# A change to a kernel

A Trainium2 kernel in Tile. Each change is traced through the code before it is run; then its result is given, and at the end why.

## The reference

~~~python
import numpy as np
import jax
import jax.numpy as jnp
def _softmax(x, axis=-1):
    return jax.nn.softmax(x, axis=axis)
def _gelu(x):
    return jax.nn.gelu(x, approximate=True)
def _silu(x):
    return jax.nn.silu(x)
def _sigmoid(x):
    return jax.nn.sigmoid(x)
def _layernorm(x, axis=-1, eps=1e-05):
    m = jnp.mean(x, axis=axis, keepdims=True)
    v = jnp.var(x, axis=axis, keepdims=True)
    return (x - m) / jnp.sqrt(v + eps)
def _scatter_add(tgt, idx, src, axis=0):
    return tgt.at[idx].add(src)
def _segment_sum(src, seg, n):
    return jax.ops.segment_sum(src, seg, n)
kernel_name = 'mk_prb_d1_jaxref_r4_046dae'
def setup_inputs(seed: int=0):
    np.random.seed(seed)
    _w = jnp.asarray
    def _L0_attn_setup():
        import jax, jax.numpy as jnp
        import numpy as np
        D_MODEL = 1024
        N_HEADS = 32
        HEAD_DIM = D_MODEL // N_HEADS
        CLIP_QKV = 8.0
        ALIBI_BIAS_MAX = 8.0
        LN_EPS = 1e-05
        def _alibi_slopes(n_heads: int, bias_max: float) -> jnp.ndarray:
            next_pow2 = 2 ** int(np.ceil(np.log2(n_heads)))
            m = np.arange(1, next_pow2 + 1, dtype=np.float32) * (bias_max / next_pow2)
            slopes = 1.0 / np.power(2.0, m)
            if next_pow2 != n_heads:
                slopes = np.concatenate([slopes[1::2], slopes[::2]])[:n_heads]
            return jnp.asarray(slopes)
        def _layer_norm(x, w, b):
            mu = jnp.mean(x, axis=-1, keepdims=True)
            var = jnp.mean(jnp.square(x - mu), axis=-1, keepdims=True)
            return (x - mu) * jax.lax.rsqrt(var + LN_EPS) * w + b
        key = jax.random.key(seed)
        ks = jax.random.split(key, 3)
        B, S = (1, 512)
        hidden_states = jax.random.normal(ks[0], (B, S, D_MODEL), dtype=jnp.float32)
        Wqkv = jax.random.normal(ks[1], (3 * D_MODEL, D_MODEL), dtype=jnp.float32) * 0.02
        Wout = jax.random.normal(ks[2], (D_MODEL, D_MODEL), dtype=jnp.float32) * 0.02
        return {'hidden_states': hidden_states, 'Wqkv': Wqkv, 'q_ln_w': jnp.ones((D_MODEL,), jnp.float32), 'q_ln_b': jnp.zeros((D_MODEL,), jnp.float32), 'k_ln_w': jnp.ones((D_MODEL,), jnp.float32), 'k_ln_b': jnp.zeros((D_MODEL,), jnp.float32), 'Wout': Wout}
    _L0_attn_in = _L0_attn_setup()
    def _L0_ffn_setup():
        import jax, jax.numpy as jnp
        import numpy as np
        def binarize_weight(W):
            alpha = jnp.mean(jnp.abs(W), axis=tuple(range(1, W.ndim)), keepdims=True)
            return alpha * jnp.sign(W)
        key = jax.random.key(seed)
        k1, k2, k3 = jax.random.split(key, 3)
        B, S, D_IN, D_OUT = (4, 512, 1024, 1024)
        x = jax.random.normal(k1, (B, S, D_IN), dtype=jnp.float32)
        weight_real = jax.random.normal(k2, (D_OUT, D_IN), dtype=jnp.float32)
        bias = jax.random.normal(k3, (D_OUT,), dtype=jnp.float32)
        return {'x': x, 'weight_real': weight_real, 'bias': bias}
    _L0_ffn_in = _L0_ffn_setup()
    _d = {'L0_attn_hidden_states': _L0_attn_in['hidden_states'], 'L0_attn_Wqkv': _L0_attn_in['Wqkv'], 'L0_attn_q_ln_w': _L0_attn_in['q_ln_w'], 'L0_attn_q_ln_b': _L0_attn_in['q_ln_b'], 'L0_attn_k_ln_w': _L0_attn_in['k_ln_w'], 'L0_attn_k_ln_b': _L0_attn_in['k_ln_b'], 'L0_attn_Wout': _L0_attn_in['Wout'], 'L0_ffn_weight_real': _L0_ffn_in['weight_real'], 'L0_ffn_bias': _L0_ffn_in['bias']}
    _x0 = _d['L0_attn_hidden_states']
    _d['L0_attn_hidden_states'] = jax.random.normal(jax.random.fold_in(jax.random.key(seed), 1), (2, 1024, 1024), dtype=_x0.dtype)
    del _x0
    return _d
def reference(L0_attn_hidden_states, L0_attn_Wqkv, L0_attn_q_ln_w, L0_attn_q_ln_b, L0_attn_k_ln_w, L0_attn_k_ln_b, L0_attn_Wout, L0_ffn_weight_real, L0_ffn_bias):
    def _L0_attn_ref(hidden_states, Wqkv, q_ln_w, q_ln_b, k_ln_w, k_ln_b, Wout):
        import jax, jax.numpy as jnp
        import numpy as np
        D_MODEL = 1024
        N_HEADS = 32
        HEAD_DIM = D_MODEL // N_HEADS
        CLIP_QKV = 8.0
        ALIBI_BIAS_MAX = 8.0
        LN_EPS = 1e-05
        def _alibi_slopes(n_heads: int, bias_max: float) -> jnp.ndarray:
            next_pow2 = 2 ** int(np.ceil(np.log2(n_heads)))
            m = np.arange(1, next_pow2 + 1, dtype=np.float32) * (bias_max / next_pow2)
            slopes = 1.0 / np.power(2.0, m)
            if next_pow2 != n_heads:
                slopes = np.concatenate([slopes[1::2], slopes[::2]])[:n_heads]
            return jnp.asarray(slopes)
        def _layer_norm(x, w, b):
            mu = jnp.mean(x, axis=-1, keepdims=True)
            var = jnp.mean(jnp.square(x - mu), axis=-1, keepdims=True)
            return (x - mu) * jax.lax.rsqrt(var + LN_EPS) * w + b
        B, S, _ = hidden_states.shape
        qkv = jnp.einsum('bsd,ed->bse', hidden_states, Wqkv)
        qkv = jnp.clip(qkv, -CLIP_QKV, CLIP_QKV)
        q, k, v = jnp.split(qkv, [D_MODEL, 2 * D_MODEL], axis=-1)
        q = _layer_norm(q, q_ln_w, q_ln_b)
        k = _layer_norm(k, k_ln_w, k_ln_b)
        q = q.reshape(B, S, N_HEADS, HEAD_DIM)
        k = k.reshape(B, S, N_HEADS, HEAD_DIM)
        v = v.reshape(B, S, N_HEADS, HEAD_DIM)
        scale = HEAD_DIM ** (-0.5)
        scores = jnp.einsum('bqhd,bkhd->bhqk', q, k) * scale
        slopes = _alibi_slopes(N_HEADS, ALIBI_BIAS_MAX)
        pos = jnp.arange(S)
        rel = (pos[None, :] - pos[:, None]).astype(jnp.float32)
        scores = scores + slopes[None, :, None, None] * rel[None, None]
        causal = pos[None, :] <= pos[:, None]
        scores = jnp.where(causal[None, None], scores, jnp.float32(-1e+30))
        probs = jax.nn.softmax(scores, axis=-1)
        out = jnp.einsum('bhqk,bkhd->bqhd', probs, v).reshape(B, S, D_MODEL)
        return jnp.einsum('bsd,ed->bse', out, Wout)
    def _L0_ffn_ref(x, weight_real, bias):
        import jax, jax.numpy as jnp
        import numpy as np
        def binarize_weight(W):
            alpha = jnp.mean(jnp.abs(W), axis=tuple(range(1, W.ndim)), keepdims=True)
            return alpha * jnp.sign(W)
        W = binarize_weight(weight_real)
        return jnp.einsum('bsi,oi->bso', x, W) + bias
    x = L0_attn_hidden_states
    xn = _layernorm(x, axis=-1)
    x = x + _L0_attn_ref(xn, L0_attn_Wqkv, L0_attn_q_ln_w, L0_attn_q_ln_b, L0_attn_k_ln_w, L0_attn_k_ln_b, L0_attn_Wout) + _L0_ffn_ref(xn, L0_ffn_weight_real, L0_ffn_bias)
    return x
_drawn_inputs = setup_inputs
def setup_inputs(seed=0):
    import zlib
    import numpy as np
    out = dict(_drawn_inputs(seed))
    spreads = {'L0_attn_q_ln_w': (1.0, 0.6),
     'L0_attn_q_ln_b': (0.0, 0.8),
     'L0_attn_k_ln_w': (1.0, 0.6),
     'L0_attn_k_ln_b': (0.0, 0.8)}
    factors = {'L0_attn_Wqkv': 8.0, 'L0_attn_Wout': 8.0}
    for name, (base, spread) in spreads.items():
        noise = np.random.default_rng([zlib.crc32(name.encode()), seed]).standard_normal(out[name].shape)
        drawn = base * np.exp(spread * noise) if base else spread * noise
        out[name] = jnp.asarray(drawn.astype(out[name].dtype))
    for name, factor in factors.items():
        out[name] = (out[name] * factor).astype(out[name].dtype)
    return out
~~~

## The kernel

This version passes the check below.

~~~python
from contextlib import ExitStack
import concourse.bass as bass
import concourse.tile as tile
from concourse import mybir
from concourse.masks import make_identity
from concourse._compat import with_exitstack
FP = mybir.dt.float32
FR = mybir.dt.float32r
BF = mybir.dt.bfloat16
AF = mybir.ActivationFunctionType
ALU = mybir.AluOpType
AX = mybir.AxisListType
N_HEADS = 32
HEAD_DIM = 32
CLIP_QKV = 8.0
ALIBI_BIAS_MAX = 8.0
EPS = 1e-5
MASKED = -3.0e38
LOWEST = -3.4e38
@with_exitstack
def parallel_block_kernel(
    ctx: ExitStack,
    tc: tile.TileContext,
    x: bass.AP,
    wqkv_t: bass.AP,
    q_w: bass.AP,
    q_b: bass.AP,
    k_w: bass.AP,
    k_b: bass.AP,
    wout_t: bass.AP,
    wffn_t: bass.AP,
    bias: bass.AP,
    out: bass.AP,
):
    nc = tc.nc
    B, S, D = x.shape
    P = 128
    NT = S // P
    NC = D // P
    HALF = 512
    NH2 = D // HALF
    G = 4
    NQB = S // HALF
    NQ = HALF // P
    LAG = 9
    RING = 28
    AHEAD, BEHIND = 70, 24
    ONE, SHORT, TURN = 0.915, 1.03, 0.55
    BEFORE = 0.4
    PART, FOLD, SWITCH = 0.95 / 512, 0.3 / 512, 0.1
    QK_SCALE = HEAD_DIM ** (-0.5)
    slopes = [2.0 ** (-(h + 1) * ALIBI_BIAS_MAX / N_HEADS) for h in range(N_HEADS)]
    ctx.enter_context(tc.manual_schedule())
    const = ctx.enter_context(tc.tile_pool(name="const", bufs=1))
    pair_pool = ctx.enter_context(tc.tile_pool(name="pair", bufs=2))
    wpool = ctx.enter_context(tc.tile_pool(name="w", bufs=RING))
    group = ctx.enter_context(tc.tile_pool(name="group", bufs=3))
    work = ctx.enter_context(tc.tile_pool(name="work", bufs=2))
    small = ctx.enter_context(tc.tile_pool(name="small", bufs=4))
    dram = ctx.enter_context(tc.tile_pool(name="dram", bufs=2, space=bass.MemoryType.DRAM))
    ps_s = ctx.enter_context(tc.tile_pool(name="ps_s", bufs=7, space=bass.MemoryType.PSUM))
    ps_o = ctx.enter_context(tc.tile_pool(name="ps_o", bufs=1, space=bass.MemoryType.PSUM))
    nc.scalar.preload_act_table_set("natural_log_exp_and_others")
    ident = const.tile([P, P], FP, tag="ident", name="ident")
    make_identity(nc, ident)
    ident_b = const.tile([P, P], BF, tag="ident_b", name="ident_b")
    nc.vector.tensor_copy(ident_b, ident)
    ones_b = const.tile([P, P], BF, tag="ones_b", name="ones_b")
    nc.vector.memset(ones_b, 1.0)
    ones = const.tile([P, HEAD_DIM], FP, tag="ones", name="ones")
    nc.vector.memset(ones, 1.0)
    mean_w = const.tile([P, P], FP, tag="mean_w", name="mean_w")
    nc.vector.memset(mean_w, 1.0 / D)
    eps_t = const.tile([P, 1], FP, tag="eps", name="eps_t")
    nc.vector.memset(eps_t, EPS)
    NO = NT
    rel = const.tile([P, S], FP, tag="rel", name="rel")
    behind = const.tile([P, P], FP, tag="behind", name="behind")
    pos = const.tile([P, G, NQ], FP, tag="pos", name="pos")
    off = const.tile([P, NO], FP, tag="off", name="off")
    kpos = const.tile([P, N_HEADS, NO], FP, tag="kpos", name="kpos")
    inv_q = const.tile([P, NC], FP, tag="inv_q", name="inv_q")
    lnp = const.tile([P, 4, NC], FP, tag="lnp", name="lnp")
    lnq = const.tile([P, 2, NC], FP, tag="lnq", name="lnq")
    shift_b = const.tile([P, NQ, P], BF, tag="shift", name="shift_b")
    def constants():
        for j, src in enumerate((q_w, q_b, k_w, k_b)):
            nc.sync.dma_start(lnp[:, j, :], src)
        yield 0.0
        nc.gpsimd.iota(
            rel,
            pattern=[[1, S]],
            base=-(S - P),
            channel_multiplier=-1,
            allow_small_or_imprecise_dtypes=True,
        )
        nc.gpsimd.affine_select(
            out=rel,
            in_=rel,
            compare_op=ALU.is_ge,
            fill=MASKED,
            base=S - P,
            pattern=[[-1, S]],
            channel_multiplier=1,
        )
        nc.gpsimd.memset(behind, 0.0)
        nc.gpsimd.affine_select(
            out=behind,
            in_=behind,
            compare_op=ALU.is_ge,
            fill=MASKED,
            base=0,
            pattern=[[1, P]],
            channel_multiplier=-1,
        )
        nc.gpsimd.iota(
            pos,
            pattern=[[0, G], [P, NQ]],
            base=-(HALF // 2),
            channel_multiplier=1,
            allow_small_or_imprecise_dtypes=True,
        )
        nc.gpsimd.iota(
            off,
            pattern=[[P, NO]],
            base=-(NT - NT // NQB) * P - HALF // 2,
            channel_multiplier=1,
            allow_small_or_imprecise_dtypes=True,
        )
        for h in range(N_HEADS):
            if h % 2 == 0:
                yield 0.0
            nc.gpsimd.tensor_scalar(kpos[:, h, :], off, slopes[h], None, ALU.mult)
            r0 = HEAD_DIM * (h % G)
            nc.vector.memset(
                inv_q[r0 : r0 + HEAD_DIM, h // G : h // G + 1], QK_SCALE / slopes[h]
            )
        for j in range(2):
            nc.vector.tensor_tensor(lnq[:, j, :], lnp[:, j, :], inv_q, ALU.mult)
        nc.gpsimd.memset(shift_b, 0.0)
    W = {}
    NI = NC // 2
    ORDER = ("11", "21", "t2", "t3", "t4", "t1", "22")
    kept = {}
    todo = []
    room = [0]
    def half(n):
        return slice(n * HALF, (n + 1) * HALF)
    def plan_load(what, block, c, src):
        def do():
            w = wpool.tile([P, HALF], FP, tag="w", name=f"w_{what}_{block}_{c}")
            nc.sync.dma_start(w, src() if callable(src) else src)
            W[what, block, c] = w
        todo.append((1, do))
    def plan_sum(what, to, a, b, c):
        def do():
            more = W[what, b, c]
            if to == "t3":
                w = W.pop((what, b, c))
            else:
                w = wpool.tile([P, HALF], FP, tag="w", name=f"w_{what}_{to}_{c}")
            eng = nc.vector if what == "k0" else nc.gpsimd
            eng.tensor_tensor(w, W[what, a, c], more, ALU.add)
            W[what, to, c] = w
        cost = int((to, c) != ("t4", 0)) if what == "k0" else 1
        if to == "t3":
            cost = int((what, c) == ("k0", 0))
        todo.append((cost, do))
    def plan_store(what, to, c):
        def do():
            name = f"{what[0]}{to}{c}"
            d = dram.tile([P, HALF], FP, tag=f"w{name}", name=f"wd_{name}", bufs=1)
            nc.gpsimd.dma_start(d, W[what, to, c])
            kept[name] = d
        todo.append((0, do))
    def block_of(src, e0, block):
        r = (int(block[0]) - 1) * HALF
        return src[r : r + HALF, e0 : e0 + D][:, half(int(block[1]) - 1)]
    def plan_again(what, src, e0):
        for block in ORDER:
            for c in range(NI):
                if block[0] == "t":
                    at = lambda name=f"{what[0]}{block}{c}": kept[name]
                else:
                    at = block_of(src, e0, block)[c * P : (c + 1) * P, :]
                plan_load(what, block, c, at)
    later = []
    def plan_first(what, src, e0):
        def put(block, c):
            plan_load(what, block, c, block_of(src, e0, block)[c * P : (c + 1) * P, :])
        start = what == "k0"
        for block in ("11", "21"):
            for c in range(NI):
                put(block, c)
                for _ in range(min(2, len(later))):
                    plan_store(*later.pop(0))
        if start:
            for c in range(NI):
                for block in ("12", "22"):
                    put(block, c)
        for c in range(NI + 2):
            if c < NI and not start:
                for block in ("12", "22"):
                    put(block, c)
            if 0 < c <= NI:
                plan_sum(what, "t1", "11", "12", c - 1)
                plan_sum(what, "t2", "22", "t1", c - 1)
                if not start:
                    plan_sum(what, "t3", "22", "12", c - 1)
            if c > 1:
                for to in ("t1", "t2", "t3"):
                    later.append((what, to, c - 2))
            while later and not start:
                plan_store(*later.pop(0))
        if start:
            for c in range(NI):
                plan_sum(what, "t3", "22", "12", c)
        for c in range(NI + 1):
            if c < NI:
                plan_sum(what, "t4", "21", "t2", c)
            if c > 0:
                later.append((what, "t4", c - 1))
            while later and not start:
                plan_store(*later.pop(0))
    for b in range(B):
        for what, e0 in (("k", D), ("q", 0), ("v", 2 * D)):
            (plan_first if b == 0 else plan_again)(f"{what}{b}", wqkv_t, e0)
    sg = {}
    def plan_signs(n, c):
        def do():
            w = wpool.tile([P, HALF], FP, tag="w", name=f"w_f_{n}_{c}")
            nc.sync.dma_start(w, wffn_t[c * P : (c + 1) * P, half(n)])
            W["f", n, c] = w
            sg[n, c] = wpool.tile([P, HALF], FR, tag="w", name=f"sg_{n}_{c}")
        todo.append((2, do))
    for n in range(NH2):
        for c in range(NC):
            plan_signs(n, c)
    plan_again("o", wout_t, 0)
    def load_weights(count):
        room[0] += count
        while todo and todo[0][0] <= room[0]:
            cost, do = todo.pop(0)
            room[0] -= cost
            do()
    done = set()
    sides = []
    def advance_sides():
        time = 0.0
        for s in list(sides):
            cost = next(s, None)
            if cost is None:
                sides.remove(s)
            else:
                time += cost
        return time
    def io_tile(name):
        return work.tile([P, D], FP, tag="io", name=name, bufs=5)
    def raw_tile(name):
        return work.tile([P, D], FP, tag="raw", name=name, bufs=4)
    def half_tile(name):
        return work.tile([P, HALF], FP, tag="half", name=name, bufs=2)
    def score_bank(name):
        return ps_s.tile([P, HALF], FP, tag="s", name=name)
    def fill_tile(name):
        return score_bank(name)
    def tokens(t):
        return slice(t * P, (t + 1) * P)
    kd, qd, vd, od, xd = ({} for _ in range(5))
    for b in range(B):
        for what, d in (("k", kd), ("q", qd), ("o", od)):
            d[b] = dram.tile([NC, P, S], FP, tag=f"{what}d", name=f"{what}d_{b}")
        for p in range(NT // 2):
            xd[b, p] = dram.tile([P, 8, NI, P], FP, tag=f"xd{p}", name=f"xd_{b}_{p}")
        vd[b] = dram.tile([S, D], FP, tag="vd", name=f"vd_{b}")
    A11, A12, A22, S3, S1, S2, S4 = range(7)
    A21 = S3
    FACTOR = {"11": A11, "21": A12, "t2": S2, "t3": S3, "t4": A22, "t1": S1, "22": S4}
    def pair_tile(name):
        return pair_pool.tile([P, 7, NI, P], FP, tag="pair", name=name)
    def add_up(pr, eng, c0, c1):
        def at(k):
            return pr[:, k, c0:c1, :]
        eng.tensor_tensor(at(S1), at(A21), at(A22), ALU.subtract)
        eng.tensor_tensor(at(S2), at(S1), at(A11), ALU.subtract)
        eng.tensor_tensor(at(S4), at(A12), at(S2), ALU.add)
        eng.tensor_tensor(at(S3), at(A11), at(A21), ALU.subtract)
    def seven(pr, name, what, last, take, blocks=ORDER):
        for block in blocks:
            ps = fill_tile(f"mm_{name}_{block}")
            for c in range(NI):
                nc.tensor.matmul(
                    ps,
                    pr[:, FACTOR[block], c, :],
                    W[what, block, c],
                    start=(c == 0),
                    stop=(c == NI - 1),
                )
                if last:
                    load_weights(1)
                if c < NI - 1:
                    yield ONE
            take(block, ps)
            yield ONE
    def combine(name, ra, rb, ready):
        h = {}
        def plus(dst, ps, other):
            nc.vector.tensor_tensor(dst, ps, other, ALU.add)
        def less(dst, ps, other):
            nc.vector.tensor_tensor(dst, ps, other, ALU.subtract)
        def take(block, ps):
            if block == "11":
                h["u"] = half_tile(f"u_{name}")
                nc.scalar.copy(h["u"], ps)
            elif block == "21":
                plus(ra[:, half(0)], ps, h["u"])
            elif block == "t2":
                plus(h["u"], ps, h["u"])
            elif block == "t3":
                h["u3"] = half_tile(f"u3_{name}")
                plus(h["u3"], ps, h["u"])
            elif block == "t4":
                plus(rb[:, half(0)], ps, h["u3"])
            elif block == "t1":
                less(rb[:, half(1)], ps, h.pop("u3"))
                less(h["u"], ps, h["u"])
                ready(1, rb)
            else:
                plus(ra[:, half(1)], ps, h.pop("u"))
                ready(0, ra)
        return take
    def stats_of(src, what):
        stats = small.tile([P, NH2, 6], FP, tag="stats", name=f"stats_{what}")
        for n in range(NH2):
            nc.vector.bn_stats(stats[:, n, :], src[:, half(n)])
        return stats
    def spread(src, stats, what):
        mv = small.tile([P, 2], FP, tag="mv", name=f"mv_{what}")
        nc.vector.bn_aggr(mv, stats.rearrange("p n s -> p (n s)"))
        rstd = small.tile([P, 1], FP, tag="rstd", name=f"rstd_{what}")
        nc.scalar.activation(rstd, mv[:, 1:2], AF.Ln, bias=eps_t)
        nc.scalar.activation(rstd, rstd, AF.Exp, scale=-0.5)
        yield 0.0
        mean, var = mv[:, 0:1], mv[:, 1:2]
        t = small.tile([P, 1], FP, tag="newton", name=f"newton_{what}")
        nc.vector.tensor_scalar(var, var, EPS, -0.5, ALU.add, ALU.mult)
        nc.vector.scalar_tensor_tensor(t, rstd, var, rstd, ALU.mult, ALU.mult)
        nc.vector.scalar_tensor_tensor(rstd, t, 1.5, rstd, ALU.add, ALU.mult)
        nc.vector.scalar_tensor_tensor(t, mean, -1.0, rstd, ALU.mult, ALU.mult)
        yield 0.0
        nc.scalar.activation(src, src, AF.Identity, bias=t, scale=rstd)
    def transposed(src, c0, what):
        ps = ps_s.tile([P, 4, P], FP, tag="s", name=f"tr_{what}_{c0}")
        for j in range(4):
            nc.tensor.transpose(
                ps[:, j, :], src[:, (c0 + j) * P : (c0 + j + 1) * P], ident
            )
        return ps
    pairs = {}
    xin = {}
    def load_x(b, t):
        xin[b, t] = io_tile(f"x_{b}_{t}")
        nc.sync.dma_start(xin[b, t], x[b, tokens(t), :])
    xn = {}
    def normalize_x(b, t):
        what = f"x{b}_{t}"
        xn[b, t] = xin.pop((b, t))
        yield from spread(xn[b, t], stats_of(xn[b, t], what), what)
    def turn_x(b, t):
        p = t // 2
        if t % 2 == 0:
            pairs[b, p] = pair_tile(f"xT_{b}_{p}")
        pr, d = pairs[b, p], xd[b, p]
        src = xn.pop((b, t))
        for c0, k in ((0, (A11, A21)[t % 2]), (NI, (A12, A22)[t % 2])):
            ps = transposed(src, c0, f"x{b}_{t}")
            nc.scalar.copy(pr[:, k, :, :], ps)
            yield TURN
        if t + 2 < NT:
            load_x(b, t + 2)
        if t % 2 == 0:
            nc.gpsimd.dma_start(d[:, 1:3], pr[:, A11 : A12 + 1])
        else:
            nc.gpsimd.dma_start(d[:, 0], pr[:, A21])
            add_up(pr, nc.vector if (b, p) == (0, 0) else nc.gpsimd, 0, NI)
            done.add(("x", b, p))
            yield 0.0
            nc.gpsimd.dma_start(d[:, 3:], pr[:, A22:])
    def layernorm(b, t):
        yield from normalize_x(b, t)
        for _ in range(3):
            yield 0.0
        yield from turn_x(b, t)
    def load_pair(b, p):
        pairs[b, p] = pair_tile(f"xp_{b}_{p}")
        nc.sync.dma_start(pairs[b, p], xd[b, p][:, 1:])
    def clip(rows):
        nc.vector.tensor_scalar(rows, rows, -CLIP_QKV, CLIP_QKV, ALU.max, ALU.min)
    def to_channels(what, b, t, raw, par, at, d):
        name = f"{what}{b}_{t}"
        yield from spread(raw, stats_of(raw, name), name)
        for _ in range(3):
            yield 0.0
        dst = work.tile([P, NC, P], FP, tag="io", name=f"{what}T_{b}_{t}", bufs=5)
        for c0 in range(0, NC, 4):
            tr = transposed(raw, c0, name)
            for c in range(c0, c0 + 4):
                sc, bi = par[:, at, c : c + 1], par[:, at + 1, c : c + 1]
                nc.scalar.activation(
                    dst[:, c, :], tr[:, c - c0, :], AF.Identity, bias=bi, scale=sc
                )
            yield TURN
        nc.gpsimd.dma_start(d[b][:, :, tokens(t)].rearrange("c p s -> p c s"), dst)
        if t == NT - 2:
            done.add((what, b))
    def projected(what, b, ready):
        if what == "k":
            if b == 0:
                load_x(b, 0)
                load_weights(NI)
                load_x(b, 1)
                load_weights(3 * NI)
                yield from normalize_x(b, 0)
            yield from turn_x(b, 0)
            if b == 0:
                yield from normalize_x(b, 1)
                load_weights(2 * NI)
        for p in range(NT // 2):
            more = p + 1 < NT // 2
            if what == "k" and more:
                if p > 0:
                    sides.append(layernorm(b, 2 * p + 2))
            elif what != "k" and more:
                load_pair(b, p + 1)
            elif what in "kq":
                load_pair(b, 0)
            elif b + 1 == B:
                early.extend((signs(), prepare(*every_tile[0])))
                sides.extend(early)
            name = f"{what}{b}_{p}"
            rows = [raw_tile(f"{what}raw_{b}_{2 * p + i}") for i in range(2)]
            def clipped(i, src, p=p):
                clip(src)
                ready(2 * p + i, src)
            take = combine(name, *rows, clipped)
            pr = pairs[b, p]
            args = pr, name, f"{what}{b}", not more, take
            yield from seven(*args, ORDER[:1])
            if what == "k" and p == 0:
                yield from turn_x(b, 1)
                if b == 0:
                    load_weights(NI)
                sides.append(layernorm(b, 2))
            yield from seven(*args, ORDER[1:2])
            if what == "k" and more:
                sides.append(layernorm(b, 2 * p + 3))
            assert ("x", b, p) in done
            yield from seven(*args, ORDER[2:])
    def keys_or_queries(what, b):
        par, at, d = (lnp, 2, kd) if what == "k" else (lnq, 0, qd)
        if (what, b) == ("q", 1):
            sides.append(output_weights())
        def ready(t, rows):
            sides.append(to_channels(what, b, t, rows, par, at, d))
        return projected(what, b, ready)
    def values(b):
        if b > 0:
            sides.append(residual())
        def ready(t, rows):
            nc.gpsimd.dma_start(vd[b][tokens(t), :], rows)
            if t == NT - 3 and b + 1 < B:
                for i in range(2):
                    load_x(b + 1, i)
                    sides.append(normalize_x(b + 1, i))
            if t == NT - 2:
                done.add(("v", b))
        return projected("v", b, ready)
    early = []
    every_tile = [(b, t) for b in range(B) for t in range(NT)]
    def residual():
        for b, t in every_tile:
            nc.sync.dma_start(out[b, tokens(t), :], x[b, tokens(t), :])
            for _ in range(4):
                yield 0.0
    def output_weights():
        parts = {
            "t1": ("11", "12"),
            "t2": ("22", "11", "12"),
            "t3": ("12", "22"),
            "t4": ("21", "22", "11", "12"),
        }
        full = {}
        for n in range(4):
            for to, of in parts.items():
                if n >= len(of):
                    continue
                src = block_of(wout_t, 0, of[n])
                if n == 0:
                    full[to] = dram.tile([HALF, HALF], FP, tag=f"wo{to}", name=f"wd_o{to}", bufs=1)
                    nc.gpsimd.dma_start(full[to], src)
                else:
                    nc.gpsimd.dma_start(full[to], src, accum_op=ALU.add)
                for _ in range(5):
                    yield 0.0
        for to, w in full.items():
            for c in range(NI):
                kept[f"o{to}{c}"] = w[c * P : (c + 1) * P, :]
    signed = set()
    shared = {}
    def signs():
        ab = pair_tile("alpha_bias").rearrange("p k c q -> p (k c q)")
        shared["alpha"], shared["bias"], total = (
            ab[:, n * D : (n + 1) * D] for n in range(3)
        )
        nc.sync.dma_start(shared["bias"], bias.partition_broadcast(P))
        shared["total"] = total
        order = [(n, c) for n in range(NH2) for c in range(NC)]
        for a, (n, c) in enumerate(order):
            while ("f", *order[min(a + 2, len(order) - 1)]) not in W:
                yield 0.0
            w = W["f", n, c]
            acc = total[:, half(n)]
            if c == 0:
                nc.scalar.activation(acc, w, AF.Abs)
            else:
                size = io_tile(f"absw_{a}")[:, :HALF]
                nc.scalar.activation(size, w, AF.Abs)
                nc.vector.tensor_tensor(acc, acc, size, ALU.add)
            nc.scalar.activation(sg[n, c], w, AF.Sign)
            signed.add((n, c))
            load_weights(1)
            yield 0.0
    def magnitudes():
        for n in range(NH2):
            ps = fill_tile(f"ps_a_{n}")
            nc.tensor.matmul(
                ps, mean_w, shared["total"][:, half(n)], start=True, stop=True
            )
            nc.vector.tensor_copy(shared["alpha"][:, half(n)], ps)
            yield ONE
    split = {}
    def prepare(b, t):
        xt = work.tile([P, NC, P], FP, tag="io", name=f"xt_{b}_{t}", bufs=5)
        d = xd[b, t // 2]
        if t % 2 == 0:
            nc.sync.dma_start(xt.rearrange("p (k c) q -> p k c q", k=2), d[:, 1:3])
        else:
            nc.sync.dma_start(xt[:, :NI], d[:, 0])
            nc.sync.dma_start(xt[:, NI:], d[:, 3])
        yield 0.0
        hl = []
        for c0 in range(0, NC, NI):
            two = raw_tile(f"hl_{b}_{t}_{c0}").rearrange("p (h c q) -> p h c q", h=2, c=NI)
            hl.append(two)
            nc.scalar.copy(two[:, 0].bitcast(FR), xt[:, c0 : c0 + NI, :])
        yield 0.0
        for two, c0 in zip(hl, range(0, NC, NI)):
            nc.vector.tensor_tensor(
                two[:, 1].bitcast(FR), xt[:, c0 : c0 + NI, :], two[:, 0], ALU.subtract
            )
        split[b, t] = hl
        nc.gpsimd.dma_start(out[b, tokens(t), :], shared["bias"], accum_op=ALU.add)
    def binary_linear():
        of_signs, of_first = early
        for a, (b, t) in enumerate(every_tile):
            if a == 0:
                for _ in of_first:
                    pass
            hl = split.pop((b, t))
            last = a + 1 == len(every_tile)
            if last:
                prefetch()
            else:
                sides.append(prepare(*every_tile[a + 1]))
            def put(n, ps, b=b, t=t):
                fo = half_tile(f"fo_{b}_{t}_{n}")
                nc.vector.tensor_tensor(fo, ps, shared["alpha"][:, half(n)], ALU.mult)
                nc.gpsimd.dma_start(out[b, tokens(t), half(n)], fo, accum_op=ALU.add)
            waiting = []
            for n in range(NH2):
                ps = fill_tile(f"mm_f{b}_{t}_{n}")
                for m in range(2 * NC):
                    c = m // 2
                    while (n, c) not in signed:
                        next(of_signs)
                    nc.tensor.matmul(
                        ps,
                        hl[c // NI][:, m % 2, c % NI, :].bitcast(FR),
                        sg[n, c],
                        start=(m == 0),
                        stop=(m == 2 * NC - 1),
                    )
                    if last and m % 2 == 1:
                        load_weights(1)
                    if m % 4 == 3 and m < 2 * NC - 1:
                        yield SHORT
                waiting.append((n, ps))
                if a > 0 or n > 0:
                    if a == 0:
                        yield SHORT
                        yield from magnitudes()
                    for e in waiting:
                        put(*e)
                    waiting = []
                yield SHORT
    blocks = [(b, qb, g) for b in range(B) for qb in range(NQB) for g in range(NC)]
    outputs = [
        (b, qb, p) for b in range(B) for qb in range(NQB) for p in range(NQ // 2)
    ]
    next_out = [0]
    loaded = {}
    def prefetch():
        if next_out[0] == len(outputs):
            return
        b, qb, p = outputs[next_out[0]]
        final = (b, qb) == blocks[-1][:2]
        parts = NI - final
        if ("o", b, qb, NI + parts - 1) not in done:
            return
        next_out[0] += 1
        t = qb * NQ + 2 * p
        pr = pair_tile(f"ot_{b}_{t}")
        for k, c0, n, u in (
            (A11, 0, NI, t),
            (A21, 0, NI, t + 1),
            (A12, NI, parts, t),
            (A22, NI, parts, t + 1),
        ):
            nc.sync.dma_start(
                pr[:, k, :n, :], od[b][c0 : c0 + n, :, tokens(u)].rearrange("c p s -> p c s")
            )
        def sums():
            yield 0.0
            yield 0.0
            add_up(pr, nc.gpsimd, 0, parts)
        sides.append(sums())
        loaded[b, qb, p] = pr, sides[-1]
    def output():
        for e in outputs:
            b, qb, p = e
            t = qb * NQ + 2 * p
            while e not in loaded or ("o", b, qb, NC - 1) not in done:
                prefetch()
                if ("o", b, qb, NC - 1) not in done:
                    yield None
            pr, sums = loaded.pop(e)
            for _ in sums:
                pass
            if (b, qb) == blocks[-1][:2]:
                ot = st["ot", b, qb, NC - 1]
                for k, i in ((A12, 0), (A22, 1)):
                    nc.vector.tensor_copy(pr[:, k, NI - 1, :], ot[:, tokens(2 * p + i)])
                add_up(pr, nc.vector, NI - 1, NI)
            def ready(i, rows, b=b, t=t):
                nc.gpsimd.dma_start(out[b, tokens(t + i), :], rows, accum_op=ALU.add)
            rows = [raw_tile(f"or_{b}_{t + i}") for i in range(2)]
            take = combine(f"o{b}_{t}", *rows, ready)
            mine = next_out[0]
            for cost in seven(pr, f"o{b}_{t}", "o", False, take):
                if next_out[0] == mine:
                    prefetch()
                yield cost
    def pieces():
        for b in range(B):
            yield from keys_or_queries("k", b)
            yield from keys_or_queries("q", b)
            yield from values(b)
        yield from binary_linear()
        yield from output()
    left = {"pieces": pieces(), "time": 0.0, "odd": False}
    def fill(time):
        left["time"] += time
        while left["time"] > 0.0:
            cost = next(left["pieces"], None)
            if cost is None:
                left["time"] = 0.0
                break
            left["odd"] = not left["odd"]
            left["time"] -= cost + (0.0 if left["odd"] else advance_sides())
    def fill_until(what):
        while what not in done:
            left["time"] = 0.0
            fill(0.01)
    st = {}
    def load_keys(b, qb, g):
        q = group.tile([P, HALF], FP, tag="q", name=f"qg_{b}_{qb}_{g}", bufs=5)
        nc.sync.dma_start(q, qd[b][g][:, half(qb)])
        k = []
        for n in range(qb + 1):
            k.append(group.tile([P, HALF], FP, tag="k", name=f"kg_{b}_{qb}_{g}_{n}", bufs=6))
            nc.sync.dma_start(k[n], kd[b][g][:, half(n)])
        st["q", b, qb, g], st["k", b, qb, g] = q, k
    def load_values(b, qb, g):
        v = []
        for n in range(qb + 1):
            v.append(
                group.tile([P, NQ, P], FP, tag="v", name=f"vg_{b}_{qb}_{g}_{n}", bufs=4)
            )
            nc.sync.dma_start(
                v[n],
                vd[b][half(n), g * P : (g + 1) * P].rearrange("(t p) d -> p t d", p=P),
            )
        st["v", b, qb, g] = v
    def open_block(*block):
        st[("mx",) + block] = small.tile(
            [P, G, NQ], FP, tag="mx", name="mx_{}_{}_{}".format(*block), bufs=3
        )
    def first_units(qb):
        units = []
        for i in range(qb * NQ, (qb + 1) * NQ):
            for k0 in range(0, (i + 1) * P, HALF):
                units.append([(i, k0, min(HALF, (i + 1) * P - k0))])
        return paired(units, lambda r: r[2])
    def second_units(qb):
        return paired(
            [[(kt, max(kt * P - qb * HALF, 0))] for kt in range((qb + 1) * NQ)],
            lambda r: HALF - r[1],
        )
    def paired(units, size):
        full = [u for u in units if size(u[0]) == HALF]
        rest = sorted((u for u in units if size(u[0]) < HALF), key=lambda u: -size(u[0]))
        out = []
        while rest:
            u = rest.pop(0)
            for w in rest:
                if size(u[0]) + size(w[0]) == HALF:
                    rest.remove(w)
                    u = u + w
                    break
            out.append(u)
        return full + out
    def first_scores(b, qb, g, unit):
        q = st["q", b, qb, g]
        name = "s1_{}_{}_{}_{}".format(b, g, *unit[0][:2])
        banks = [score_bank(f"{name}_{j}") for j in range(G)]
        c0 = 0
        for i, k0, n in unit:
            k = st["k", b, qb, g][k0 // HALF]
            for j in range(G):
                r = slice(32 * j, 32 * j + 32)
                nc.tensor.matmul(
                    banks[j][:, c0 : c0 + n],
                    q[r, tokens(i - qb * NQ)],
                    k[r, :n],
                    start=True,
                    stop=True,
                )
            c0 += n
        for j in range(G):
            c0 = 0
            for i, k0, n in unit:
                at = i - qb * NQ
                o0 = S - (i + 1) * P + k0
                m = st["mx", b, qb, g][:, j, at : at + 1]
                sums = work.tile(
                    [P, HALF], FP, tag="sums", name=f"sums{name}_{j}_{c0}", bufs=1
                )
                nc.vector.tensor_tensor_reduce(
                    out=sums[:, :n],
                    in0=banks[j][:, c0 : c0 + n],
                    in1=rel[:, o0 : o0 + n],
                    scale=1.0,
                    scalar=LOWEST if k0 == 0 else m,
                    op0=ALU.add,
                    op1=ALU.max,
                    accum_out=m,
                )
                c0 += n
    def shifts(b, qb, g):
        mx = st.pop(("mx", b, qb, g))
        sh = small.tile([P, G, NQ], FP, tag="sh", name=f"sh_{b}_{qb}_{g}", bufs=2)
        nc.gpsimd.tensor_tensor(sh, mx, pos, ALU.add)
        nc.gpsimd.tensor_scalar(sh, sh, -1.0, None, ALU.mult)
        sb = shift_b.rearrange("p i (j r) -> p j i r", j=G)
        for n in range(3):
            nc.gpsimd.tensor_copy(sb[:, :, :, n], sh)
            if n < 2:
                nc.gpsimd.tensor_tensor(sh, sh, sb[:, :, :, n], ALU.subtract)
        yield True
        ps = ps_s.tile([P, NQ, P], BF, tag="s", name=f"trs_{b}_{qb}_{g}")
        for i in range(NQ):
            nc.tensor.transpose(ps[:, i, :], shift_b[:, i, :], ident_b)
        rows = small.tile([P, HALF], BF, tag="rows", name=f"rows_{b}_{qb}_{g}", bufs=4)
        nc.scalar.copy(rows, ps.rearrange("p i q -> p (i q)"))
        st["rows", b, qb, g] = rows
    def second_scores(b, qb, g, unit):
        q, rows = st["q", b, qb, g], st["rows", b, qb, g]
        name = f"{b}_{g}_{qb}_{unit[0][0]}"
        banks = [score_bank(f"s2_{name}_{j}") for j in range(G)]
        c0 = 0
        for kt, q0 in unit:
            k = st["k", b, qb, g][kt // NQ]
            c1 = c0 + HALF - q0
            for j in range(G):
                r = slice(32 * j, 32 * j + 32)
                nc.tensor.matmul(
                    banks[j][:, c0:c1],
                    k[r, tokens(kt % NQ)],
                    q[r, q0:],
                    start=(c0 == 0),
                    stop=False,
                )
            c0 = c1
        c0 = 0
        for kt, q0 in unit:
            c1 = c0 + HALF - q0
            for j in range(G):
                r = slice(32 * j, 32 * j + 3)
                nc.tensor.matmul(
                    banks[j][:, c0:c1],
                    ones_b[r, :],
                    rows[r, q0:],
                    start=False,
                    stop=(c1 == HALF or (kt, q0) == unit[-1]),
                )
            c0 = c1
        for j in range(G):
            c0 = 0
            for kt, q0 in unit:
                if kt >= qb * NQ:
                    at = banks[j][:, c0 : c0 + P]
                    nc.vector.tensor_tensor(at, at, behind, ALU.add)
                c0 += HALF - q0
        for j in range(G):
            h = g * G + j
            pT = work.tile([P, HALF], FP, tag="pT", name=f"pT_{name}_{j}", bufs=16)
            c0 = 0
            for kt, q0 in unit:
                c1 = c0 + HALF - q0
                a = kt - qb * NQ + NT - NQ
                nc.scalar.activation(
                    pT[:, c0:c1],
                    banks[j][:, c0:c1],
                    AF.Exp,
                    bias=kpos[:, h, a : a + 1],
                    scale=slopes[h],
                )
                c0 = c1
            st["pT", name, j] = pT
            if unit[0][0] == 0:
                st["sum", b, qb, g, j] = pT
                continue
            c0 = 0
            for kt, q0 in unit:
                c1 = c0 + HALF - q0
                part_sum = st["sum", b, qb, g, j][:, q0:]
                late = (b, qb, g) == blocks[-1] and kt > NT // 2
                eng = nc.vector if late else nc.gpsimd
                eng.tensor_tensor(part_sum, part_sum, pT[:, c0:c1], ALU.add)
                c0 = c1
    def weigh_values(b, qb, g, unit, last):
        name = f"{b}_{g}_{qb}_{unit[0][0]}"
        opening = unit[0][0] == 0
        if opening:
            st["o"] = ps_o.tile([P, HALF], FP, tag="o", name=f"o_{b}_{g}_{qb}")
        po = st["o"]
        c0 = 0
        for kt, q0 in unit:
            v = st["v", b, qb, g][kt // NQ]
            c1 = c0 + HALF - q0
            for j in range(G):
                nc.tensor.matmul(
                    po[32 * j : 32 * j + 32, q0:],
                    v[:, kt % NQ, 32 * j : 32 * j + 32],
                    st["pT", name, j][:, c0:c1],
                    start=opening,
                    stop=last and (kt, q0) == unit[-1],
                )
            c0 = c1
        for j in range(G):
            del st["pT", name, j]
        if last:
            ot = work.tile([P, HALF], FP, tag="ot", name=f"o_{b}_{g}_{qb}")
            nc.scalar.copy(ot, st.pop("o"))
            st["ot", b, qb, g] = ot
    def divide(b, qb, g):
        ps = score_bank(f"den_{b}_{g}_{qb}")
        for j in range(G):
            nc.tensor.matmul(
                ps[32 * j : 32 * j + 32, :],
                ones,
                st.pop(("sum", b, qb, g, j)),
                start=True,
                stop=True,
            )
        inv = work.tile([P, HALF], FP, tag="inv", name=f"inv_{b}_{g}_{qb}", bufs=1)
        nc.scalar.activation(inv, ps, AF.Ln)
        nc.scalar.activation(inv, inv, AF.Exp, scale=-1.0)
        ot = st["ot", b, qb, g]
        if (b, qb, g) == blocks[-1]:
            nc.vector.tensor_tensor(ot, ot, inv, ALU.mult)
        else:
            nc.gpsimd.tensor_tensor(ot, ot, inv, ALU.mult)
            nc.gpsimd.dma_start(od[b][g][:, half(qb)], ot)
        done.add(("o", b, qb, g))
    first, second, opens, closes, weighs, ends = [], [], {}, {}, {}, {}
    for b, qb, g in blocks:
        opens[len(first)] = b, qb, g
        weighs[len(second) + LAG] = b, qb, g
        first += [(b, qb, g, unit) for unit in first_units(qb)]
        second += [(b, qb, g, unit) for unit in second_units(qb)]
        ends[len(second) - 1] = b, qb, g
        closes[len(first)] = b, qb, g
    steps = len(first) + LAG + 1
    def time_of(n):
        time = 0.0
        if n < len(first):
            time += sum(r[2] for r in first[n][3]) * PART + SWITCH
        for m, part_ in ((n - LAG, PART + FOLD), (n - LAG - 1, PART)):
            if 0 <= m < len(second):
                time += sum(HALF - r[1] for r in second[m][3]) * part_ + SWITCH
        return time
    middle = len(first) // B + LAG
    proj = NT // 2 * len(ORDER) * NI * ONE
    shares = []
    for n0, n1, fills in (
        (0, middle, 3 * proj + AHEAD * ONE + 6 * NT * TURN),
        (middle, steps, 1.5 * proj + 2 * NC * ONE + B * NT * 8 * SHORT - BEHIND * ONE),
    ):
        shares.append((fills + sum(time_of(n) for n in range(n0, n1))) / (n1 - n0))
    sides.append(constants())
    fill_until(("q", 0))
    load_keys(*blocks[0])
    fill(proj - AHEAD * ONE)
    chains = []
    for n in range(steps + 1):
        if n + 3 in opens:
            block = opens[n + 3]
            fill_until(("q", block[0]))
            load_keys(*block)
        if n + 2 in weighs:
            block = weighs[n + 2]
            fill_until(("v", block[0]))
            load_values(*block)
        if n in opens:
            open_block(*opens[n])
        if n < len(first):
            first_scores(*first[n])
        closing = shifts(*closes[n]) if n in closes else None
        if closing:
            next(closing)
        m = n - LAG
        if m - 2 in ends:
            divide(*ends[m - 2])
        free = max(shares[n >= middle] - time_of(n), 0.0)
        fill(free * BEFORE)
        if 0 <= m - 1 < len(second):
            weigh_values(*second[m - 1], m - 1 in ends)
        if 0 <= m < len(second):
            second_scores(*second[m])
        for c in chains:
            next(c, None)
        chains = [closing] if closing else []
        fill(free * (1.0 - BEFORE))
    fill(float("inf"))
_OUT = ((2, 1024, 1024), "float32")
def kernel(**inputs):
    import numpy as _np
    import concourse.bacc as _bacc
    import concourse.tile as _tile
    from concourse import mybir as _mybir
    from concourse.bass_utils import run_bass_kernel_spmd as _run
    def given(name):
        return _np.asarray(inputs[name])
    def columns(name):
        return _np.ascontiguousarray(given(name).reshape(-1, 128).T)
    def transposed(name):
        return _np.ascontiguousarray(given(name).T)
    laid = {
        "x": _np.ascontiguousarray(given("L0_attn_hidden_states")),
        "wqkv_t": transposed("L0_attn_Wqkv"),
        "q_w": columns("L0_attn_q_ln_w"),
        "q_b": columns("L0_attn_q_ln_b"),
        "k_w": columns("L0_attn_k_ln_w"),
        "k_b": columns("L0_attn_k_ln_b"),
        "wout_t": transposed("L0_attn_Wout"),
        "wffn_t": transposed("L0_ffn_weight_real"),
        "bias": _np.ascontiguousarray(given("L0_ffn_bias")),
    }
    nc = _bacc.Bacc("TRN2", target_bir_lowering=False, num_devices=1)
    arrays, args = {}, []
    for name, a in laid.items():
        arrays[f"in_{name}_dram"] = a
        args.append(
            nc.dram_tensor(
                f"in_{name}_dram", a.shape, _mybir.dt.from_np(a.dtype), kind="ExternalInput"
            ).ap()
        )
    shape, dtype = _OUT
    args.append(
        nc.dram_tensor(
            "out_dram", shape, _mybir.dt.from_np(_np.dtype(dtype)), kind="ExternalOutput"
        ).ap()
    )
    with _tile.TileContext(nc) as tc:
        parallel_block_kernel(tc, *args)
    r = _run(nc, [arrays], core_ids=[0])
    return r.results[0]["out_dram"]
~~~

## The check

Each version is built for the chip and then run in the instruction-level simulator with its race detector on. The run must end, and the outputs must be finite and agree with the reference within bounds. A version can fail by a data race, a semaphore race, a deadlock, NaN or inf, wrong values, a read of memory that it has not written, or a refusal by the build. The simulator fills memory that was never written with NaN and refuses most reads of bytes that still belong to an earlier tile. Tile gives a tile its slot at its first write; tiles of one tag take their slots in the order in which the code first writes them, while other ready work may be reordered; a deadlock over slots is found when the kernel is built. The race detector takes semaphore waits and drains, with what follows from them, as order. Queue order serves between TensorE's matmuls and transposes, except in the row-tile case below; on another engine it does not order a compute instruction's write after an earlier compute instruction's read, whatever the distance. It also counts as data races, when nothing orders them, two engines on one PSUM bank and 32-partition quadrant, reads included; two matmuls from different row tiles of one tiling mode into one bank and quadrant; and two Pool instructions in which different Q7 cores both read or both write the same 16 partitions, the cores being counted from each operand's start partition. A wait on an engine's compute instruction covers its earlier compute instructions. Most reads of SBUF or PSUM bytes last written under another tensor's name are refused, padding included.

## Change 1, to the kernel above

~~~diff
--- before.py
+++ after.py
@@ -529,7 +529,8 @@
             nc.scalar.activation(sg[n, c], w, AF.Sign)
             signed.add((n, c))
             load_weights(1)
-            yield 0.0
+            if a % 2 == 1 or ("f", *order[min(a + 4, len(order) - 1)]) not in W:
+                yield 0.0
     def magnitudes():
         for n in range(NH2):
             ps = fill_tile(f"ps_a_{n}")
@@ -817,7 +818,7 @@
         for j in range(G):
             c0 = 0
             for kt, q0 in unit:
-                if kt >= qb * NQ:
+                if kt >= qb * NQ and b > 0:
                     at = banks[j][:, c0 : c0 + P]
                     nc.vector.tensor_tensor(at, at, behind, ALU.add)
                 c0 += HALF - q0
@@ -837,6 +838,20 @@
                 )
                 c0 = c1
             st["pT", name, j] = pT
+            c0 = 0
+            for kt, q0 in unit:
+                if kt >= qb * NQ and b == 0:
+                    at = pT[:, c0 : c0 + P]
+                    nc.gpsimd.affine_select(
+                        out=at,
+                        in_=at,
+                        compare_op=ALU.is_ge,
+                        fill=0.0,
+                        base=0,
+                        pattern=[[1, P]],
+                        channel_multiplier=-1,
+                    )
+                c0 += HALF - q0
             if unit[0][0] == 0:
                 st["sum", b, qb, g, j] = pT
                 continue
~~~

### Trace

1. The diff, in order.
   - Hunk 1, `signs()`: the unconditional `yield 0.0` becomes conditional on `a` odd or `order[a+4]` not yet in `W`. It touches the pace of tags "w" (28 slots) and "io" (5), and the `next(of_signs)` protocol.
   - Hunk 2, `second_scores`: the VectorE addition of `behind` into the diagonal [128,128] part of a PSUM bank is dropped for `b == 0`.
   - Hunk 3, `second_scores`: for `b == 0`, GpSimd `affine_select` zeroes part of `pT[:, c0:c0+P]` in place, after Exp and before the running sum.

2. Hunk 1, trips. `order` has 16 entries.
   - At a=0 the wait requires order[2]. If order[4] is loaded there is no yield, and a=1 requires order[3]. Loads are popped from `todo` in order, so order[3] is in `W`. At a=1 the generator yields.
   - At a=14, min(18,15)=15, already required by the wait, so there is no yield. a=15 is odd and yields.
   - Could `next(of_signs)` raise StopIteration? It is called only while (n,c) is unsigned. The final entry is signed at a=15, before its yield, so the call returns normally.

3. Hunk 1, slots. Does signing sooner overcommit the 28 slots of tag "w"?
   - `plan_signs` costs 2: one slot for `w` and one reserved for `sg`.
   - Signing makes `w` dead and then calls `load_weights(1)`. Each last-pass V matmul also returns one after the read that ends its weight.
   - Every unit of room is therefore backed by a slot whose last reader is already in the code, whatever the interleaving. `sg` takes a slot that was already charged.
   - The `absw` tiles in "io" are read by the next line's VectorE add, so two in a row wait only on earlier, complete uses.
   - This closes on `todo.append((2, do))` together with `room[0] -= cost`.

4. Hunk 3, orientation. Scores in the second pass are `matmul(banks, k[r, tokens], q[r, q0:])`, so partition = key and column = query.
   - `affine_select` evaluates 0 - p + i >= 0, keeps query i >= key p and fills 0.0 elsewhere. This is the same expression that builds `behind`.
   - For qb=0, kt=1, q0=128, so columns c0..c0+127 are queries 128..255 against keys 128..255: the diagonal.
   - For a pair such as [(1,128),(3,384)], c0 is 0 and then 384, and widths 384+128=512 agree with `c0 += HALF - q0`.
   - For qb=1, kt=4..7 take the branch and kt=0..3 are fully visible. The mask indexes are right.

5. Hunk 3, engine and order.
   - `pT` is fp32 in SBUF, so GpSimd may read and write it. No PSUM operand is involved.
   - ScalarE writes `pT`, Pool rewrites it, then Pool's `part_sum` addition and TensorE's `weigh_values` read it. All of these are tracked accesses to one Tile tile.
   - For kt=0 the select precedes `st["sum", ...] = pT`, so the sum starts masked.
   - Different-core hazard: all Pool operands here start at partition 0, so each core stays on its own 16 partitions.
   - Neighbours on VectorE: with the `behind` add gone, Exp waits directly on the TensorE group that closes with `stop`. The bank then has TensorE followed by ScalarE, still a tracked dependency. No race is found.

6. Hunk 2, what now goes through Exp. Can a future key's exponent be large before it is masked?
   - The first pass computes `m` as the maximum of raw score + `rel`, with `rel` masked for future keys. The shift therefore covers only past keys.
   - `lnq` is scaled by `QK_SCALE / slopes[h]`, and Exp applies `scale=slopes[h]` with bias `kpos`. The `pos` and `off` offsets combine to key minus query.
   - The net exponent is s(q,k) + slope·(k-q) - max over past of (s + slope·(k'-q)), where s is the scaled dot product.
   - For visible keys it is at most about 0. For future keys it is unbounded by this shift.

7. Numbers. slopes[0] = 2^(-8/32) = 2^-0.25 = 0.841.
   - Take b=0, qb=0, g=0, j=0, kt=0, query 0, key 127. Only key 0 is visible, so the maximum is s(0,0).
   - The exponent is 0.841·127 + s(0,127) - s(0,0) = 106.8 + difference.
   - fp32 exp overflows above about 88.7. The difference would have to be below -18 to avoid it.
   - Normalised q and k, with weights e^(0.6·noise) and biases of spread 0.8, give mean squares near 2.7 per channel. The dot product over 32 channels, times 0.177, spreads by roughly 3, somewhat more with heavy weights.
   - Keys 106..127 all have ALiBi terms above 88.7 (0.841·106=89.1), so many entries would have to be low at once.
   - Head 1 has slope 0.707 and 0.707·127=89.8, another candidate.
   - The first queries of each later diagonal tile meet the same distances. Their past maximum is at least their own-key term, of the same modest size. Overflow is met in practice across many entries.

8. Is that inf harmless because the select replaces it?
   - The Exp instruction writes fp32 `pT[:, c0:c1]`, so +inf is stored in SBUF before `affine_select` runs.
   - A pure select discards it and neither the sum nor the values see it, so the output could be finite and right.
   - The forecast category includes inf that turns up on the way, and the ScalarE output is where it does. The Trainium skill does not say what the simulator does with an overflowed activation.
   - The previous code kept this path finite: `MASKED = -3.0e38` is added before Exp, and times a slope below 1 it stays representable and gives exp = 0. The change removes that guard for b=0 only.

9. Correction check on the bias: does `kpos` or the bf16 shift reduce the exponent?
   - For qb=0, kt=0: a = 0 - 0 + 8 - 4 = 4. `off` at 4 is 512 - (8-4)·128 - 256 + p = p - 256, and `pos` for query 0 is -256.
   - The difference is p - q = 127 for key 127, query 0, so the offsets cancel exactly and nothing caps the exponent.

10. Weighing. Masks, slots, the generator protocol and ordering all close. The remaining fault is the unmasked Exp of future keys: exponents near 107 in head 0 on the very first second-pass unit, on every schedule. It is the first thing met. The remaining doubt is whether an intermediate inf, later overwritten with 0.0, is tolerated. The forecast is a failure by inf on the way.

Verdict before the run: it produces NaN or inf (chance of passing: 24 in 100).

### Result

The version produced NaN or inf.

~~~text
NonfiniteError: dt.float32@s2_0_0_0_0_0_2329_set:[[512, 128], [1, 512]]_acted has 219 nonfinite elements, 0.33416748046875%
~~~

## Trying a fix

Steps 6 to 8 found it: `s2_0_0_0_0_0` is batch 0, group 0, block 0, key tile 0, head 0, and `_acted` its Exp. Its 219 nonfinite elements are 0.334% of 128 × 512. Steep heads need the mask before Exp; group 0 holds the steepest four.

~~~diff
--- before.py
+++ after.py
@@ -819,5 +819,5 @@
             c0 = 0
             for kt, q0 in unit:
-                if kt >= qb * NQ and b > 0:
+                if kt >= qb * NQ and (b > 0 or g == 0):
                     at = banks[j][:, c0 : c0 + P]
                     nc.vector.tensor_tensor(at, at, behind, ALU.add)
@@ -841,5 +841,5 @@
             c0 = 0
             for kt, q0 in unit:
-                if kt >= qb * NQ and b == 0:
+                if kt >= qb * NQ and b == 0 and g > 0:
                     at = pT[:, c0 : c0 + P]
                     nc.gpsimd.affine_select(
~~~

Group 0 regains `behind` before Exp, so its masked exponents underflow to zero. From group 1 on, the slope is at most 0.42, so the distance term stays below 54; overflow then needs a score difference above 35, against a spread of a few units. The remaining groups of batch 0 keep the Pool select. That margin depends on the data, and the select's values and slot order remain untested to the end, but all traced clean. Chance of passing: 86 in 100.

The patched version passed the check.

The pass shows that `behind` before Exp in group 0 of batch 0 is enough. The failed run stopped in head 0 and showed the need there alone; the distance terms of heads 2 and 3, below 76 and 64, do not overflow by themselves. The pass also carries the new sign pacing and the Pool select to the end; the patched version was not run on a chip. The patch cures the fault. It gives up moving one group in eight of batch 0 off VectorE. Groups 1 to 7 rest on a margin in the drawn scores, with no bound in the code; a slope steep enough, or wider scores, would need the same guard.

## Why change 1 failed

The printed error decides the case: an inf in the Exp's own result (`_acted`) is a failure, even one that a later write replaces. Before the change, adding `behind` ahead of Exp kept every diagonal block finite.

By the code, every bad element is a future key that the select replaces before the sum or `weigh_values` reads it. The output should therefore stay finite on a chip, if the select discards inf, which was not run.

The trace in hindsight. The forecast was right. Step 6 decided it, by noting that the shift covers only past keys; step 7 supplied the size and step 9 confirmed that the offsets cancel to the plain distance.

Step 3's "wait only on earlier, complete uses" was asserted rather than traced for the five "io" slots. The patched version keeps that hunk and passes, so the check finds no fault there. Step 8's doubt whether an overwritten inf is tolerated is settled for the Exp's own result: it is not. The same step's "could be finite and right" was not run for infinite entries; the pass shows only that the select gives right values on finite ones.

To carry over. When a causal mask moves from before an exponential to after it, compute the largest exponent of the masked entries against the subtracted maximum. If that maximum was taken over visible keys only, a growing position bias can overflow even though the entries are zeroed later.
